# A change to a kernel

A Trainium2 kernel in Tile. Each change is traced through the code before it is run; then its result is given, and at the end why.

## The inputs

From the reference program:

~~~python
kernel_name = 'mk_conv_preact_d4_conv_nchw64_d0df46'
~~~

The reference program's inputs, by name, type and shape:

~~~text
x: float32 [4, 64, 256, 256]
L0_conv_w_in: float32 [384, 64]
L0_conv_w_dw: float32 [384, 1, 3, 3]
L0_conv_fft_filter: float32 [384, 1, 1, 8, 5]
L0_conv_w_out: float32 [64, 192]
L1_conv_kernel: float32 [64, 64, 3, 3]
L2_conv_core: float32 [64, 64, 1, 1]
L2_conv_periphery: float32 [8]
L2_conv_threshold: float32 [1]
L2_conv_scale: float32 [1]
L3_conv_weights1: float32 [64, 64, 16, 16, 2]
L3_conv_weights2: float32 [64, 64, 16, 16, 2]
~~~

## The kernel

This version passes the check below. Parts that the changes do not touch are left out, as marked.

~~~python
from contextlib import ExitStack
from itertools import count
import numpy as np
import concourse.bass as bass
import concourse.tile as tile
from concourse import mybir
from concourse._compat import with_exitstack
F32 = mybir.dt.float32
U32 = mybir.dt.uint32
AF = mybir.ActivationFunctionType
ALU = mybir.AluOpType
PSUM = bass.MemoryType.PSUM
DRAM = bass.MemoryType.DRAM
C = 64
HID = 192
PATCH = 8
# ... lines 17 to 19 left out
def _patch_kernel():
# ... lines 21 to 23 left out
    for kw in range(p // 2 + 1):
        edge = kw in (0, p // 2)
        for kh in range(p // 2 + 1 if edge else p):
# ... lines 27 to 31 left out
            rows.append(np.cos(ang).ravel())
            pick.append(sel.ravel())
            if not (edge and kh in (0, p // 2)):
                rows.append(np.sin(ang).ravel())
                pick.append(sel.ravel())
    fwd = np.array(rows)
    inv = np.linalg.inv(fwd)
    base = np.einsum("dr,r,rf->fdr", inv, fwd[:, 0], np.array(pick)).sum(-1).reshape(-1, p, p)
    i = np.arange(-p + 1, p + 2) % p
    return base[:, i[:, None], i[None, :]].reshape(base.shape[0], -1)
def _fno_dft(H, W):
    m = MODES
    kh = np.concatenate([np.arange(m), np.arange(-m, 0)])
# ... lines 45 to 49 left out
    ew = np.stack([np.concatenate([cw, -sw], 1), np.concatenate([sw, cw], 1)], 1)
# ... lines 51 to 54 left out
    iw = np.concatenate([ck * cw.T, -ck * sw.T], 0)
    return eh, ew, ei, np.concatenate([iw] * 4, 0)
def _constants(H, W):
# ... lines 58 to 63 left out
    half = np.arange(128) // C
    ones = half[:, None] == half[None, :]
    g32 = (np.arange(128) % 32) // (C // GROUPS)
    avg32 = (g32[:, None] == g32[None, :]) / np.sum(g32 == 0)
    chan = np.arange(128) % C
    sel32 = np.stack([np.arange(128)[:, None] + 32 * k == chan[None, :] for k in range(2)], 1)
    sel32[32:] = False
    out = {
        "c_ident": np.eye(128), "c_avg32": avg32, "c_sel32": sel32, "c_kext": _patch_kernel(), "c_avg": avg, "c_avgp": avgp, "c_avgx": avgx,
        "c_ones": ones, "c_eh": eh, "c_ew": ew, "c_ei": ei, "c_iw": iw,
    }
    return {k: np.ascontiguousarray(v, dtype=np.float32) for k, v in out.items()}
def _layouts(i):
    turn = np.arange(HID).reshape(-1, 2, 2).transpose(1, 0, 2).reshape(2, 3, 32)
# ... lines 78 to 84 stand in the diff
        "w_in": a["L0_conv_w_in"][by_block].T,
        "w_dw": a["L0_conv_w_dw"].reshape(2 * HID, 9)[order].reshape(3, 128, 9).transpose(1, 0, 2),
        "filt": a["L0_conv_fft_filter"].reshape(2 * HID, 40)[order].T,
        "w_out": a["L0_conv_w_out"].T[by_class],
        "k3": a["L1_conv_kernel"].transpose(1, 2, 3, 0),
        "core": a["L2_conv_core"].reshape(C, C).T,
        "peri": np.broadcast_to(a["L2_conv_periphery"], (128, 8)),
        "thr": np.broadcast_to(a["L2_conv_threshold"], (128, 1)),
        "scl": np.broadcast_to(a["L2_conv_scale"], (128, 1)),
        "wf": np.stack([a["L3_conv_weights1"], a["L3_conv_weights2"]])
# ... lines 95 to 98 left out
class _Net:
    def __init__(self, ctx, tc, a):
        self.tc, self.nc, self.a = tc, tc.nc, a
        self.B, _, self.H, self.W = a["x"].shape
        nc = self.nc
        cp = self.cp = ctx.enter_context(tc.tile_pool(name="const", bufs=1))
# ... lines 105 to 111 left out
        self.norms = []
# ... lines 113 to 124 left out
    def slot(self, k, name):
        return self.slots.tile([128, 11, self.W + 2], F32, tag=f"y{k}", name=name)
    def next_norms(self):
        for parts in list(self.norms):
            if next(parts, self) is self:
                self.norms.remove(parts)
    def stats_tile(self, name, n):
        return self.sp.tile([128, 72, 6], F32, tag="bst", name=name)[:, 0:n]
    def group_norm(self, *args):
        for _ in self.group_norm_parts(*args):
            pass
    def sums_parts(self, n, b, acc, c, size):
# ... lines 137 to 146 left out
        return self.group_norm_parts(n, b, aggregate)
    def group_norm_parts(self, n, b, bst, avg=None):
        same, moved = avg or (self.avg, self.avg)
        nc, sp = self.nc, self.sp
        mv = sp.tile([128, 2], F32, tag="mv", name=f"mv{n}_{b}")
        if callable(bst):
            bst(mv)
        else:
            nc.vector.bn_aggr(mv, bst.rearrange("p n s -> p (n s)"))
        yield
        ps = self.small(f"gn{n}_{b}")
        nc.tensor.matmul(ps[:, 0:1], same, mv[:, 0:1], start=True, stop=True)
        if moved is not same:
            nc.tensor.matmul(ps[:, 1:2], moved, mv[:, 0:1], start=True, stop=True)
        gm = sp.tile([128, 1], F32, tag="gm", name=f"gm{n}_{b}")
        nc.vector.tensor_copy(gm, ps[:, 0:1])
        d = sp.tile([128, 1], F32, tag="gd", name=f"gd{n}_{b}")
        nc.vector.tensor_sub(d, mv[:, 0:1], gm)
        q = sp.tile([128, 1], F32, tag="gq", name=f"gq{n}_{b}")
        nc.vector.scalar_tensor_tensor(q, d, d, mv[:, 1:2], ALU.mult, ALU.add)
        if moved is not same:
            nc.vector.tensor_copy(gm, ps[:, 1:2])
        yield
        ps2 = self.small(f"gv{n}_{b}")
        nc.tensor.matmul(ps2[:, 0:1], moved, q, start=True, stop=True)
        v = sp.tile([128, 1], F32, tag="gv", name=f"gvs{n}_{b}")
        nc.vector.tensor_scalar(v, ps2[:, 0:1], EPS, None, ALU.add)
        r, nb = self.r[n][:, b : b + 1], self.nb[n][:, b : b + 1]
        nc.gpsimd.tensor_tensor(r, v, self.mhalf, ALU.pow)
        nc.vector.scalar_tensor_tensor(nb, gm, -1.0, r, ALU.mult, ALU.mult)
    def group_norm32_parts(self, n, b, bst):
        nc, sp, avg, sel = self.nc, self.sp, self.avg32, self.sel32
        mv = sp.tile([128, 2, 2], F32, tag="mv2", name=f"mv{n}_{b}")
        for k in range(2):
            nc.vector.bn_aggr(mv[:, k, :], bst[:, k].rearrange("p n s -> p (n s)"))
# ... lines 182 to 205 left out
    def normalize(self, dst, src, n, b, p0=0, p1=128):
        self.nc.scalar.activation(
            dst, src, AF.Identity, bias=self.nb[n][p0:p1, b : b + 1], scale=self.r[n][p0:p1, b : b + 1]
        )
    def layer0(self, dst):
        with ExitStack() as ctx:
            self._layer0(ctx, dst)
    def _layer0(self, ctx, dst):
        tc, nc, a, B, H, W = self.tc, self.nc, self.a, self.B, self.H, self.W
        pool = lambda name, bufs, **k: ctx.enter_context(tc.tile_pool(name=name, bufs=bufs, **k))
        pp = pool("l0p", 1, space=PSUM)
        turn = count()
        def banks(name):
            return pp.tile([128, 2, 512], F32, tag=f"p{next(turn) % 4}", name=name)
        self.small = lambda name: banks(name)[:, 0, :]
        P = PATCH
        HW2 = W // 2
        NP = H // P
        HC = W // P // 2 + 1
        CW = 2 * HC
        NJ = H // 8
        Q = 32
        NC = 112
        PB = HID // 4
        NR = 11
        L = CW * NR
        NG = PB // 4
        halves = [slice(0, C), slice(C, 128)]
        quarters = [slice(k * Q, (k + 1) * Q) for k in range(4)]
        blocks = [(b, i0) for b in range(B) for i0 in range(-1, NP, NR)]
        NB, NI = len(blocks), len(blocks) // B
        cp = pool("l0c", 1)
        p_xn, p_x = pool("l0xn", NR + 1), pool("l0x", 4)
# ... lines 239 to 245 stand in the diff
            n = 4 * W // 512
            for i in range(n):
                nc.vector.bn_stats(bst[:, k * n + i, :], tf[:, i * 512 : (i + 1) * 512])
        new_bst0 = lambda b: self.sp.tile([128, NJ * 4 * W // 512, 6], F32, tag="bst0", name=f"bst0_{b}")
        ctx_a = ExitStack()
        p_a = ctx_a.enter_context(tc.tile_pool(name="l0a", bufs=1))
        p_s = ctx_a.enter_context(tc.tile_pool(name="l0as", bufs=7))
        filt, kext = self.load("filt", p_a), self.load("c_kext", p_a)
        wdw = self.load("w_dw", p_a)
        tab = p_a.tile([128, 6, 5, 225], F32, name="tab")
        kx = p_a.tile([128, 17, 17], F32, name="kx")
        def tables(t):
# ... lines 258 to 260 left out
            at = lambda y, x: kx[:, y : y + 15, x : x + 15]
            for y in range(3):
                w = lambda x: wdw[:, t, 3 * y + x : 3 * y + x + 1]
                o = lambda c: tab[:, y, c].rearrange("p (u v) -> p u v", v=15)
                nc.vector.tensor_scalar(o(0), at(y, 0), w(0), None, ALU.mult)
                nc.vector.tensor_scalar(o(1), at(y, 2), w(2), None, ALU.mult)
                nc.vector.scalar_tensor_tensor(o(2), at(y, 1), w(1), o(0), ALU.mult, ALU.add)
                nc.vector.scalar_tensor_tensor(o(3), at(y, 1), w(1), o(1), ALU.mult, ALU.add)
                nc.vector.scalar_tensor_tensor(o(4), at(y, 2), w(2), o(2), ALU.mult, ALU.add)
# ... lines 270 to 273 left out
        ROWS = {"own": {6: 3, 7: 0}, "next": {6: 2, 7: 4}}
        COLS = {"own": {6: 2, 7: 0}, "next": {6: 1, 7: 3}}
        def pieces():
# ... lines 277 to 279 left out
            for base, rk, ck in ((32, "own", "own"), (96, "own", "next"), (112, "next", "own"), (140, "next", "next")):
                for r in (6, 7):
                    for q in (6, 7):
                        out.append(((ROWS[rk][r], COLS[ck][q]), r, q, 1, 1, base + 2 * (r - 6) + q - 6, 1))
                if rk == "own":
                    for q in (6, 7):
                        out.append(((5, COLS[ck][q]), 0, q, 6, 1, base + 4 + q - 6, 2))
                if ck == "own":
                    for r in (6, 7):
                        out.append(((ROWS[rk][r], 4), r, 0, 1, 6, base + 16 + 6 * (r - 6), 1))
            out.append(full(5, 2, 4, 32 + 28))
            return out
        def weights(t, copies):
            for hh in range(2):
                T = p_a.tile([128, 4, 8, NC + Q], F32, tag=f"T{hh}", name=f"T_{t}_{hh}")
                nc.gpsimd.memset(T[:, :, :, 116:128], 0.0)
                for k, ((yr, xc), r, q, rn, qn, col, step) in enumerate(pieces()):
                    tb = tab[:, yr, xc]
                    dims = [(-15, 4), (-1, 8)] + ([(15, rn)] if rn > 1 else []) + ([(1, qn)] if qn > 1 else [])
                    s = bass.AP(
                        tensor=tb.tensor, offset=tb.offset + (r + 7 - 4 * hh) * 15 + q + 7, ap=[tb.ap[0]] + dims
                    )
                    n = rn * qn
                    d = T[:, :, :, col : col + (n - 1) * step + 1 : step]
                    if n == 1:
                        d = d.rearrange("p a b c -> p a (b c)")
                    copies[k % len(copies)](d, s)
                for h in range(2):
# ... lines 308 to 317 stand in the diff
        wo6 = cp.tile([128, C], F32, name="wo6")
        rows_of = lambda p: [
            (blocks[p][0], blocks[p][1] + t) for t in range(NR + 1) if 0 <= blocks[p][1] + t < NP
        ]
        def load_x(row, p_x=p_x):
            b, i = row
            x0[row] = p_x.tile([128, P, HW2], F32, tag="x", name=f"x0_{b}_{i}")
            for s in range(2):
                nc.sync.dma_start(x0[row][halves[s]], a["x"][b, :, P * i : P * i + P, s * HW2 : (s + 1) * HW2])
        def normalize_x(row):
            b, i = row
            xn = xns[row] = p_xn.tile([128, HW2 // P, P, P], F32, tag="xn", name=f"xn_{b}_{i}")
            self.normalize(
                xn.rearrange("p m r w -> p r m w"), x0.pop(row).rearrange("p r (m w) -> p r m w", w=P), 0, b
            )
        E1, O1, O2, E2 = 0, HC, 1, HC
        def expand(p, kb, t):
            b, i0 = blocks[p]
            ps = [banks(f"psu_{p}_{kb}_{t}_{s}") for s in range(2)]
            xn = xns[b, i0 + t]
            lo, hi = halves
            pairs = t % 2 == 0
            for k in range(2):
                for m in range(4):
                    n, at = 2 * (4 * k + m), slice(2 * PB * m, 2 * PB * (m + 1))
                    for s in range(2):
                        if pairs:
                            nc.tensor.matmul(
                                ps[s][:, k, at], xn[halves[s], n : n + 2].rearrange("p n r w -> p (n r w)"),
                                win[halves[s], kb, 0 : 2 * PB], start=True, stop=True,
                            )
                            continue
                        for odd in range(2):
                            nc.tensor.matmul(
                                ps[s][halves[1 - odd], k, at], xn[halves[s], n + odd].rearrange("p r w -> p (r w)"),
                                win[halves[s], kb, PB * (1 - odd) : PB * (3 - odd)], start=True, stop=True,
                            )
            at = lambda h, o: u[h, :, t * CW + o : t * CW + o + 8].rearrange("p c (s m) -> p c s m", s=2)
            for s, copy in enumerate((nc.scalar.copy, nc.vector.tensor_copy)):
                v = ps[s][:, :, 0 : 8 * PB].rearrange("p s (m c) -> p c s m", m=4)
                if pairs:
                    for h, o, k, c in ((lo, O1, lo, 0), (hi, O2, lo, PB), (lo, E1 + 1, hi, 0), (hi, E2 + 1, hi, PB)):
                        copy(at(h, 8 * s + o), v[k, c : c + PB])
                    continue
                copy(at(slice(0, 128), 8 * s + 1), v[:, 0:PB])
                copy(at(hi, 8 * s + E2 + 1), v[lo, PB:])
                copy(at(lo, 8 * s + O1), v[hi, PB:])
        def load_w(j):
# ... lines 366 to 374 stand in the diff
            v = u[halves[h], c]
            o, step = (((E1, O1 - E1), (O1, E1 + 1 - O1)), ((E2, O2 - E2), (O2, E2 + 1 - O2)))[h][right]
            return bass.AP(
                tensor=v.tensor, offset=v.offset + down * CW + o, ap=[v.ap[0], [CW, NR], [step, 2], [1, HC]]
            )
        def convolve(p, kb, g):
            ps = [banks(f"pc_{p}_{kb}_{g}_{k}") for k in range(2)]
            G = NG * kb + g
            w = wl[p * (HID // 8) + G // 2]
            out = lambda lo, m, k, h: ps[k][lo : lo + m, h, 0:L].rearrange("p (i x j) -> p i x j", i=NR, x=2)
            for k in range(2):
# ... lines 386 to 392 stand in the diff
                for k in range(2):
                    for c in range(2):
# ... lines 395 to 401 stand in the diff
            h = p_h.tile([128, 2, L], F32, tag="h", name=f"h_{p}_{kb}_{g}")
            for k in range(2):
                nc.scalar.activation(h[:, k], ps[k][:, 0, 0:L], AF.Gelu)
                nc.vector.tensor_mul(h[:, k], h[:, k], ps[k][:, 1, 0:L])
# ... lines 406 to 504 stand in the diff
                nc.sync.dma_start(t[halves[s]], src_t[b, :, j, s])
        def next_stats(b, j):
            if b not in bst0s:
                bst0s[b] = new_bst0(b)
            input_stats(st.pop((b, j)), j, bst0s[b])
            if j == NJ - 1:
                self.norms.append(self.group_norm_parts(0, b, bst0s.pop(b)))
        ordered = tc.manual_schedule(
            engines={
                mybir.EngineType.PE, mybir.EngineType.DVE, mybir.EngineType.Activation, mybir.EngineType.SP
            }
        )
        with ordered:
# ... lines 518 to 520 left out
            parts = {}
            def first_stats(k):
                if k >= NJ:
                    return
                t = parts[k] = p_s.tile([128, 4, W], F32, tag="x", name=f"st_{k}")
                nc.sync.dma_start(t.rearrange("p r w -> p (r w)"), flat[:, 4 * W * k : 4 * W * (k + 1)])
            for s in range(2):
                nc.sync.dma_start(win[halves[s]], a["w_in"].rearrange("c (k n) -> c k n", k=4))
                nc.sync.dma_start(wo6[halves[s]], a["w_out"][128:HID])
            nc.sync.dma_start(wo1, a["w_out"][0:128])
# ... lines 531 to 533 left out
            for k in range(NJ):
# ... lines 535 to 537 left out
                input_stats(parts.pop(k), k, bst0)
                first_stats(k + 7)
            rows = rows_of(0)
            for row in rows[:7]:
                load_x(row, p_s)
            for row in rows[7:11]:
                load_x(row)
            for j in range(3):
                load_w(j)
            self.group_norm(0, 0, bst0, avgs)
            for k, row in enumerate(rows):
# ... lines 549 to 555 stand in the diff
            sources = [[p_1, p_6, p_r]]
            rows_u = u[:, :, 0 : (NR + 1) * CW].rearrange("p c (t w) -> p c t w", w=CW)
            lo, hi = halves
            nc.gpsimd.memset(rows_u[lo, :, :, E1], 0.0)
            nc.gpsimd.memset(rows_u[lo, :, :, O1 + HC - 1], 0.0)
            nc.gpsimd.memset(rows_u[hi, :, :, 0], 0.0)
# ... lines 562 to 584 stand in the diff
                b, i0 = blocks[p]
                rows = rows_of(p)
                after = rows_of(p + 1) if p + 1 < NB else []
                fresh = [row for row in after if row not in xns]
                for t in (0, NR):
                    if not 0 <= i0 + t < NP:
                        nc.gpsimd.memset(rows_u[:, :, t], 0.0)
                nk = [] if b + 1 >= B else list(range(p % NI * NJ // NI, (p % NI + 1) * NJ // NI))
                loaded = []
                for kb in range(4):
# ... lines 595 to 600 stand in the diff
                            load_w(p * (HID // 8) + G // 2 + 3)
# ... lines 602 to 609 stand in the diff
                                    for k in loaded[: 1 if nk else 2]:
                                        next_stats(b + 1, loaded.pop(0))
                                if nk:
                                    k = nk.pop(0)
                                    load_stats(b + 1, k)
                                    loaded.append(k)
                            if kb == 2 and g == NG - 1:
                                for row in fresh[:4]:
                                    load_x(row)
                        elif 0 <= g - 1 < len(fresh):
# ... lines 620 to 623 left out
                for row in rows:
                    if row not in after:
                        xns.pop(row)
    def layer1(self, src, dst):
        with ExitStack() as ctx:
            self._layer1(ctx, src, dst)
    def _layer1(self, ctx, src, dst):
        tc, nc, a, B, H, W = self.tc, self.nc, self.a, self.B, self.H, self.W
# ... lines 632 to 635 left out
        turn = count()
        def pair(name):
            return pp.tile([128, 2, 512], F32, tag=f"p{next(turn) % 4}", name=name)
# ... lines 639 to 641 left out
        halves = [slice(0, C), slice(C, 128)]
        xns = [self.slot(2, f"xn1_{k}")[:, 0:10] for k in range(2)]
# ... lines 644 to 646 left out
        NI = len(its)
        xt, ts, ms, sums, outs, acc, folded = ({} for _ in range(7))
        def load(n):
            if n >= NI:
                return
            b, r0 = its[n]
            x = xt[n] = self.slot(n % 2, f"x1_{n}")[:, 0:10, 0:W]
            for s in range(2):
                top = r0 + 8 * s - 1
                i0, i1 = max(0, -top), min(10, H - top)
                nc.sync.dma_start(x[halves[s], i0:i1], src[b][:, top + i0 : top + i1, :])
# ... lines 658 to 660 left out
        for s in range(2):
            nc.sync.dma_start(wk[halves[s]], a["k3"])
        gs = [wk[:, 0]] + [cp.tile([128, 3, C], F32, name=f"wg{k}") for k in range(2)] + [wk[:, 2]]
        side = cp.tile([128, 3, C], F32, name="wside")
        nc.vector.tensor_add(side, wk[:, 0], wk[:, 2])
        for g, op in ((gs[1], nc.vector.tensor_add), (gs[2], nc.vector.tensor_sub)):
            op(g, side, wk[:, 1])
            nc.vector.tensor_scalar(g, g, 0.5, None, ALU.mult)
        half = cp.tile([128, C], F32, name="half")
        for s in range(2):
            nc.vector.tensor_scalar(half[halves[s]], self.ident[halves[s], halves[s]], 0.5, None, ALU.mult)
        junk = cp.tile([128, 2, 4, W], F32, name="junk")
        def fold(b):
# ... lines 674 to 678 left out
            nc.vector.scalar_tensor_tensor(w[:, 0], half, t[:, 0:1], gs[1][:, 1], ALU.mult, ALU.add)
            nc.vector.tensor_scalar(w[:, 1], half, t[:, 0:1], None, ALU.mult)
            nc.vector.tensor_sub(w[:, 1], gs[2][:, 1], w[:, 1])
            folded[b] = t[:, 1:2], w
        def normalize(n):
            if n >= NI:
                return
            b, r0 = its[n]
            x, xn = xt.pop(n), xns[n % 2]
            i0, i1 = 0, 10
            if r0 == 0:
                i0 = 1
# ... lines 691 to 697 left out
            self.normalize(xn[:, i0:i1, 1:W1], x[:, i0:i1], 1, b)
        def transform(n, *which):
            if n >= NI:
# ... lines 701 to 713 left out
        def product(n, i):
            m = ms[n, i] = pair(f"m{i}_{n}")
            w = [gs[i][:, dx] for dx in range(3)]
            if i in (1, 2):
                w[1] = folded[its[n][0]][1][:, i - 1]
            for dx in range(3):
                for s in range(2):
                    for j in range(2):
                        nc.tensor.matmul(
                            rows2(m)[halves[j], s], w[dx][halves[s]],
                            ts[n][halves[s], i, 2 * j : 2 * j + 2, dx : dx + W],
                            start=(dx == 0), stop=(dx == 2),
                        )
        def fetch(n):
            t = sums[n, 1] = p_s.tile([128, 2, 512], F32, tag="s1", name=f"s1_{n}")
            nc.scalar.activation(t, ms.pop((n, 1)), AF.Identity, bias=folded[its[n][0]][0])
        def middle(n):
            m1, m2 = sums.pop((n, 1)), ms.pop((n, 2))
# ... lines 732 to 734 left out
        def result(n, i):
# ... lines 736 to 738 left out
            nc.vector.tensor_add(
                outs[n][:, :, r : r + 3 : 2], rows2(ms.pop((n, i))), rows2(sums.pop((n, i)))
            )
        def finish(n):
# ... lines 743 to 745 left out
            o = outs.pop(n)
# ... lines 747 to 754 left out
            v = dst[b][:, r0 : r0 + 16, :].rearrange("c (s j r) w -> j c s r w", s=2, j=2)
            for j in range(2):
                nc.gpsimd.dma_start(v[j], o[halves[j]])
            if r0 + 16 == H:
                self.norms.append(self.sums_parts(2, b, acc.pop(b), acc.pop(("c", b)), H * W // 2))
# ... lines 760 to 763 left out
        ):
# ... lines 765 to 767 left out
            for n in range(NI):
# ... lines 769 to 782 left out
                ts.pop(n)
            finish(NI - 1)
    def layer2(self, src, dst):
        with ExitStack() as ctx:
            self._layer2(ctx, src, dst)
    def _layer2(self, ctx, src, dst):
        tc, nc, a, B, H, W = self.tc, self.nc, self.a, self.B, self.H, self.W
        pool = lambda name, bufs, **k: ctx.enter_context(tc.tile_pool(name=name, bufs=bufs, **k))
        cp, p_q = pool("l2c", 1), pool("l2q", 5)
        p_z, p_m, p_s, p_r = pool("l2z", 1), pool("l2m", 2), pool("l2s", 4), pool("l2r", 3)
        p_d, pp = pool("l2d", 1), pool("l2p", 1, space=PSUM)
        turn = count()
        def pair(name):
            return pp.tile([128, 2, 512], F32, tag=f"p{next(turn) % 4}", name=name)
        self.small = lambda name: pair(name)[:, 0, :]
        rows2 = lambda t: t.rearrange("p z (r w) -> p z r w", r=2)
        Q = 32
        W1 = W + 1
        halves = [slice(0, C), slice(C, 128)]
        quarters = [slice(k * Q, (k + 1) * Q) for k in range(4)]
        z = p_z.tile([128, 2, 10, W + 2], F32, name="z")
        its = [(b, r0) for b in range(B) for r0 in range(0, H, 32)]
        NI = len(its)
        xt, xn, rt, q, masks, sels, po, bst = ({} for _ in range(8))
        def load(n, g, s, ins=None):
            if n >= NI:
                return
            b, r0 = its[n]
            if s == 0:
                xt[n, g] = self.slot(((2 * n + g) % 3) % 2, f"x2_{n}_{g}")[:, 0:10, 0:W]
            top = r0 + 16 * g + 8 * s - 1
            i0, i1 = max(0, -top), min(10, H - top)
            d = nc.sync.dma_start(xt[n, g][halves[s], i0:i1], src[b][:, top + i0 : top + i1, :])
# ... lines 816 to 820 left out
        xns = [self.slot(k, f"xn2_{i}")[:, 0:10] for i, k in enumerate((2, 2, 1))]
        for t in xns + [z[:, 0], z[:, 1]]:
            nc.gpsimd.memset(t[:, :, 0 : W + 2 : W1], 0.0)
        ones = cp.tile([128, Q], F32, name="ones")
# ... lines 825 to 829 left out
        for s in range(2):
            nc.sync.dma_start(wc[halves[s]], a["core"])
        eye = cp.tile([128, Q], F32, name="eye2")
        nc.vector.tensor_copy(eye, self.ident[:, 0:Q])
        for k in range(1, 4):
            nc.vector.tensor_add(eye, eye, self.ident[:, k * Q : (k + 1) * Q])
        wp = cp.tile([128, 8, Q], F32, name="wp")
# ... lines 837 to 844 left out
        def load_r(n, h, g, ins=None):
            if n >= NI:
                return
            if g == 0:
                rt[n, h] = p_r.tile([128, 2, 2, 2 * W], F32, tag="r", name=f"r2_{n}_{h}")
            for j in range(4):
                d = nc.sync.dma_start(rt[n, h][quarters[j], g], outer(src, n, h, j)[:, g])
                if ins:
                    self.after(d, ins)
        def normalize(n, g):
            if n >= NI:
                return
            b, r0 = its[n]
            x = xt.pop((n, g))
            t = xn[n, g] = xns[(2 * n + g) % 3]
            i0, i1 = 0, 10
            if r0 == 0 and g == 0:
                i0 = 1
# ... lines 863 to 868 left out
            self.normalize(t[:, i0:i1, 1:W1], x[:, i0:i1], 2, b)
        def differ(n, g, k):
            if n >= NI:
                return
            t = xn[n, g]
            rows, cols, p0, p1 = (
# ... lines 875 to 881 left out
            nc.vector.tensor_sub(d, p0, p1)
            nc.scalar.activation(d, d, AF.Square)
        parts = ((0, 0, 1), (0, 0, 0), (1, 1, 0), (1, 0, 0), (2, 1, 1), (2, 0, 0), (3, 1, 0), (3, 0, 1))
        def divergence(n, g, loads={}):
            if n >= NI:
                return
            ps = rows2(pair(f"div_{n}_{g}"))
            for m, (k, r, o) in enumerate(parts):
                for h in range(2):
                    for j in range(4):
                        ins = nc.tensor.matmul(
                            ps[quarters[j], h], ones[halves[h]],
                            q[n, g, k][halves[h], r + 2 * j : r + 2 * j + 2, o : o + W],
                            start=(m == 0), stop=(m == 7), tile_position=(h * C, j * Q),
                        )
                for f, args in loads.get(m, ()):
                    f(*args, ins)
            for k in range(4):
                del q[n, g, k]
            po["d", n, g] = ps
        def compare(n, g, *steps):
            if n >= NI:
                return
            if "d" in steps:
                d = q["d", n, g] = p_d.tile([128, 2, 2 * W], F32, tag="d", name=f"d_{n}_{g}")
                nc.scalar.activation(rows2(d), po.pop(("d", n, g)), AF.Identity, bias=nthr)
            if "m" in steps:
                d = q.pop(("d", n, g))
                m = masks[n, g] = p_m.tile([128, 2, 2 * W], F32, tag=f"m{g}", name=f"m_{n}_{g}")
                nc.vector.tensor_scalar(m, d, scl, 0.0, ALU.mult, ALU.is_gt)
        def convolve(n):
            if n >= NI:
                return
            for k in range(5):
                ps = rows2(pair(f"psz_{n}_{k}"))
                for h in range(2):
                    for g in range(2):
                        nc.tensor.matmul(
                            ps[halves[g], h], wc[halves[h]], xn[n, g][halves[h], 2 * k : 2 * k + 2, 1:W1],
                            start=True, stop=True, tile_position=(h * C, g * C),
                        )
                nc.scalar.copy(z[:, :, 2 * k : 2 * k + 2, 1:W1], ps)
        def tap(ps, w, n, h, dy, dx, **flags):
            for g in range(2):
                for k in range(2):
                    i = 2 * g + k
                    for j in range(4):
                        ins = nc.tensor.matmul(
                            rows2(ps[g])[quarters[j], k], w[quarters[i]],
                            z[quarters[i], h, 2 * j + dy : 2 * j + dy + 2, dx : dx + W],
                            tile_position=(i * Q, j * Q), **flags,
# ... lines 933 to 940 left out
        def periphery(n, h, loads={}):
            ps = po["o", n, h] = [pair(f"one_{n}_{h}_{g}") for g in range(2)]
            for k, (dy, dx) in enumerate(taps):
                ins = tap(ps, wp[:, k], n, h, dy, dx, start=(k == 0), stop=(k == 7))
                for f, args in loads.get(k, ()):
                    f(*args, ins)
        def select(n, h):
            ps = po.pop(("o", n, h))
# ... lines 949 to 951 left out
        def add_residual(n, h):
            for g in range(2):
                r = rt[n, h][:, g]
                nc.vector.tensor_add(r, r, sels.pop((n, h, g)))
            for j in range(4):
                for g in range(2):
                    nc.gpsimd.dma_start(outer(dst, n, h, j)[:, g], rt[n, h][quarters[j], g])
        def statistics(n, h, *gs):
            b, r0 = its[n]
            if b not in bst:
                bst[b] = self.stats_tile(f"bst3_{b}", H // 4).rearrange("p (k n) s -> p k n s", k=2)
            r = rt[n, h]
            for g in gs:
                for k in range(2):
                    nc.vector.bn_stats(bst[b][:, k, r0 // 8 + 2 * g + h, :], r[:, g, k])
            if r0 + 32 == H and h == 1 and 1 in gs:
                self.norms.append(self.group_norm32_parts(3, b, bst.pop(b)))
# ... lines 969 to 972 left out
        ):
# ... lines 974 to 983 left out
            for g in range(2):
                load_r(0, 0, g)
                normalize(1, g)
            for n in range(NI):
# ... lines 988 to 999 left out
                periphery(n, 1, {0: [(load_r, (n, 1, 0))], 3: [(load_r, (n, 1, 1))]})
# ... lines 1001 to 1008 left out
                divergence(n + 1, 1, {1: [(load_r, (n + 1, 0, 0))], 5: [(load_r, (n + 1, 0, 1))]})
# ... lines 1010 to 1016 left out
                for h in range(2):
                    rt.pop((n, h))
                for g in range(2):
                    masks.pop((n, g), None)
                    xn.pop((n, g), None)
    def layer3(self, src, dst):
        with ExitStack() as ctx:
            self._layer3(ctx, src, dst)
    def _layer3(self, ctx, src, dst):
        tc, nc, a, B, H, W = self.tc, self.nc, self.a, self.B, self.H, self.W
        pool = lambda c, name, bufs, **k: c.enter_context(tc.tile_pool(name=name, bufs=bufs, **k))
        M = MODES
        NH, NW = H // 128, W // 128
        CC, NK = 4, 2
        NX, NY = 8, 5
        turn = count()
        def load(b, c0, name, x=None):
            if x is None:
                k = next(turn) % NX
                if k < 6:
                    x = self.slot(k % 3, name).rearrange("p r w -> p (r w)")[:, 0 : CC * NH * W]
# ... lines 1038 to 1040 left out
            nc.sync.dma_start(
                x.rearrange("p c n w -> p c (n w)"),
                src[b][c0 : c0 + CC].rearrange("c (p n) w -> p c (n w)", n=NH),
# ... lines 1044 to 1046 left out
        parts = [(B - 1, c0) for c0 in range(C - NX * CC, C, CC)]
        parts += [(b, c0) for b in (B - 1, *range(B - 1)) for c0 in range(0, C, CC) if (b, c0) not in parts]
        again, bigs = {}, []
        def load_again(i, pool=None):
            k, (b, c0) = (i - NX) % (NX + NY), parts[i]
            name, x = f"x4_{b}_{c0}", None
# ... lines 1053 to 1056 left out
            elif k < NY:
                x = pool.tile([128, CC, NH, W], F32, tag="x", name=name)
            again[i] = load(b, c0, name, x)
        first = {c0: load(0, c0, f"x3_0_{c0}") for c0 in range(0, NX * CC, CC)}
# ... lines 1061 to 1067 left out
        halves = [slice(0, C), slice(C, 128)]
        with ExitStack() as c2:
            p_w = pool(c2, "l3w", 2)
# ... lines 1071 to 1073 left out
            wts, xs = {}, {}
            self.small = lambda name: ps_m.tile([128, 512], F32, tag="m", name=name)
            def load_w(k0):
                wt = wts[k0] = p_w.tile([128, 2, NK, M * C], F32, tag="w", name=f"wt_{k0}")
                nc.sync.dma_start(wt, a["wf"][:, :, k0 : k0 + NK])
            NG = C // CC
            ahs, ms, xws = {}, {}, {}
            ah_of = lambda b, n: ahs[b][n].rearrange("p (s g k r) c -> p g r k s c", s=2, g=4, k=4)
            def along_h(b, c0):
                x = first.pop(c0, None) if b == 0 else None
                x = xs[b, c0] = x or load(b, c0, f"x3_{b}_{c0}")
                ps = ps_a.tile([128, 2, W], F32, tag="a", name=f"psa_{b}_{c0}")
                for n in range(NH):
                    for j in range(2):
                        nc.tensor.matmul(
                            ps[halves[j]], eh[:, n, :], x[:, 2 * j : 2 * j + 2, n, :],
# ... lines 1090 to 1109 left out
            def along_w(b):
                psx = ps_x.tile([128, 4, 128], F32, tag="x", name=f"psx_{b}")
                for n in range(NW):
                    for ri in range(2):
                        for g in range(4):
                            nc.tensor.matmul(
# ... lines 1116 to 1118 left out
                                tile_position=(0, 32 * g),
# ... lines 1120 to 1143 left out
            groups = [(b, c0) for b in range(B) for c0 in range(0, C, CC)]
# ... lines 1145 to 1163 left out
            for k0 in range(0, M, NK):
                if k0 + NK < M and k0 > 0:
                    load_w(k0 + NK)
                wt = wts[k0]
# ... lines 1168 to 1180 left out
        with ExitStack() as c2:
# ... lines 1182 to 1196 left out
            for i, (b, c0) in enumerate(parts):
# ... lines 1198 to 1206 left out
                for o0 in range(c0, c0 + CC, 4):
# ... lines 1208 to 1215 left out
                    for o in range(4):
                        q = slice(32 * o, 32 * o + 32)
                        psy = ps_y.tile([128, NH, W], F32, tag="y", name=f"psy3_{b}_{o0}_{o}")
                        for n in range(NH):
                            nc.tensor.matmul(
                                psy[:, n, :], z[q, n], iw[q, :], start=True, stop=True,
                                tile_position=(32 * o, 0),
# ... lines 1223 to 1236 left out
    net.slots = ctx.enter_context(tc.tile_pool(name="slot", bufs=2))
# ... lines 1238 to 1240 left out
def kernel(**inputs):
    import concourse.bacc as bacc
    from concourse.bass_utils import run_bass_kernel_spmd
    B, _, H, W = inputs["x"].shape
# ... lines 1245 to 1255 left out
~~~

## The check

Each version is built for the chip and then run in the instruction-level simulator with its race detector on. The run must end, and the outputs must be finite and agree with the reference within bounds. A version can fail by a data race, a semaphore race, a deadlock, NaN or inf, wrong values, a read of memory that it has not written, or a refusal by the build. The simulator fills memory that was never written with NaN and refuses most reads of bytes that still belong to an earlier tile. Tile gives a tile its slot at its first write; tiles of one tag take their slots in the order in which the code first writes them, while other ready work may be reordered; a deadlock over slots is found when the kernel is built.

## Change 1, to the kernel above

~~~diff
--- before.py
+++ after.py
@@ -78,7 +78,7 @@
     order = np.stack([turn, HID + turn]).transpose(2, 0, 1, 3).ravel()
     n = HID // 4
     by_block = np.concatenate([np.r_[k : k + n, HID + k : HID + k + n, k : k + n] for k in range(0, HID, n)])
-    by_class = np.concatenate([turn[:, 0:2].ravel(), turn[:, 2].ravel()])
+    by_class = np.concatenate([turn[0, 2], turn[1].ravel(), turn[0, 0:2].ravel()])
     a = {k: np.asarray(v) for k, v in i.items()}
     out = {
         "x": a["x"],
@@ -239,7 +239,7 @@
         p_w, p_h = pool("l0w", 4), pool("l0h", 4)
         dr = ctx.enter_context(tc.tile_pool(name="l0d", bufs=1, space=DRAM))
         p_g = ctx.enter_context(tc.tile_pool(name="l0g", bufs=2, space=DRAM))
-        wts = [dr.tile([2, 64, 2, Q, NC], F32, name=f"wt{t}") for t in range(HID // C)]
+        wts = [dr.tile([2, 64, Q, 2, NC], F32, name=f"wt{t}") for t in range(HID // C)]
         src_t = a["x"].rearrange("b c (j s r) w -> b c j s r w", r=4, s=2)
         def input_stats(t, k, bst):
             tf = t.rearrange("p r w -> p (r w)")
@@ -308,10 +308,11 @@
                     for k, cols in ((0, [(0, 0, C), (C, 96, NC - C)]), (1, [(0, Q, NC)])):
                         for n0, c0, n in cols:
                             nc.gpsimd.dma_start(
-                                wts[t][h, 32 * hh : 32 * hh + 32, k, :, n0 : n0 + n].rearrange("i c n -> c i n"),
+                                wts[t][h, 32 * hh : 32 * hh + 32, :, k, n0 : n0 + n].rearrange("i c n -> c i n"),
                                 T[quarters[2 * h + k], :, :, c0 : c0 + n].rearrange("p a b n -> p (a b) n"),
                             )
         xns, x0, wl, st, gs, bst0s, bst1, loads, rts = ({} for _ in range(9))
+        tasks = []
         xr = lambda v: v.rearrange("c (i r) w -> r c i w", r=P)
         win = cp.tile([128, 4, 3 * PB], F32, name="win")
         wo1 = cp.tile([128, C], F32, name="wo1")
@@ -366,9 +367,9 @@
             p, k = divmod(j, HID // 8)
             if p >= NB:
                 return
-            w = wl[j] = p_w.tile([128, 2, 4, NC], F32, tag="w", name=f"w_{j}")
+            w = wl[j] = p_w.tile([128, 4, 2, NC], F32, tag="w", name=f"w_{j}")
             nc.sync.dma_start(
-                w, wts[k // 8][:, :, :, 4 * (k % 8) : 4 * (k % 8) + 4].rearrange("h i k c n -> (h i) k c n")
+                w, wts[k // 8][:, :, 4 * (k % 8) : 4 * (k % 8) + 4].rearrange("h i c k n -> (h i) c k n")
             )
         UNITS = ((64, 16, 0, 1), (80, 28, 1, 0), (108, 4, 1, 1))
         def cells(h, c, down, right):
@@ -386,7 +387,7 @@
                 for c in range(2):
                     for h in range(2):
                         nc.tensor.matmul(
-                            out(C * c, C, k, h), w[halves[h], k, 2 * (G % 2) + c, 0:C], cells(h, 4 * g + 2 * k + c, 0, 0),
+                            out(C * c, C, k, h), w[halves[h], 2 * (G % 2) + c, k, 0:C], cells(h, 4 * g + 2 * k + c, 0, 0),
                             start=True, stop=False, tile_position=(h * C, c * C), skip_group_check=True,
                         )
             for n, (c0, m, down, right) in enumerate(UNITS):
@@ -395,7 +396,7 @@
                         q = C * c + Q * (1 - k)
                         for h in range(2):
                             nc.tensor.matmul(
-                                out(q, m, k, h), w[halves[h], k, 2 * (G % 2) + c, c0 : c0 + m],
+                                out(q, m, k, h), w[halves[h], 2 * (G % 2) + c, k, c0 : c0 + m],
                                 cells(h, 4 * g + 2 * k + c, down, right),
                                 start=False, stop=(n == 2), tile_position=(h * C, q), skip_group_check=True,
                             )
@@ -406,99 +407,102 @@
             if p not in gs:
                 gs[p] = p_g.tile([2, HID // 2, 2 * Q, L], F32, tag="g", name=f"g_{p}")
             nc.gpsimd.dma_start(gs[p][:, 2 * G : 2 * G + 2].rearrange("k c p l -> (c p) k l"), h)
-        def planes(r):
+        def plane(k, r, q):
             if r < 5:
-                return [(0, 6 * r, 0, 6), (1, 4 + 2 * r, 6, 2)]
-            if r == 5:
-                return [(0, 30, 0, 2), (1, 28, 2, 4), (1, 14, 6, 2)]
-            return [(1, 16 + 6 * (r - 6), 0, 6), (1, 2 * (r - 6), 6, 2)]
+                x, at = (0, 6 * r + q) if q < 6 else (1, 4 + 2 * r + q - 6)
+            elif r == 5:
+                x, at = (0, 30 + q) if q < 2 else (1, 28 + q - 2) if q < 6 else (1, 14 + q - 6)
+            else:
+                x, at = (1, 16 + 6 * (r - 6) + q) if q < 6 else (1, 2 * (r - 6) + q - 6)
+            return (x ^ k) * Q + at
         def rows_in(p, r):
             b, i0 = blocks[p]
             lo, hi = (max(0, -i0), NR) if r < P - 1 else (0, min(NR, NP - 1 - i0))
-            return lo, hi, i0 + lo + (r == P - 1), (r + 1) % P
-        def load_g(p, r, half):
-            pools, queues = sources[p == NB - 1], (nc.sync, (nc.sync, nc.scalar)[p == NB - 1])
-            g1 = pools[0].tile([128, 4, L], F32, tag="g1", name=f"g1_{p}_{r}_{half}")
-            g6 = pools[1].tile([128, 2, L], F32, tag="g6", name=f"g6_{p}_{r}_{half}")
-            loads[p, r, half] = g1, g6
-            q0 = 4 * half
-            for x, p0, q, n in planes(r):
-                part = lambda lo, m: (max(q, lo), min(q + n, lo + m))
-                for k in range(2):
-                    at = (x ^ k) * Q + p0 - q
-                    lo, hi = part(q0, 4)
-                    if lo < hi:
-                        queues[k].dma_start(g1[halves[k], lo - q0 : hi - q0], gs[p][k, 0:C, at + lo : at + hi])
-                    for s in range(2):
-                        lo, hi = part(q0 + 2 * s, 2)
-                        if lo < hi:
-                            queues[k].dma_start(
-                                g6[quarters[2 * s + k], lo - q0 - 2 * s : hi - q0 - 2 * s],
-                                gs[p][k, C : HID // 2, at + lo : at + hi],
-                            )
-        def load_r(p, r):
-            lo, hi, j0, rr = rows_in(p, r)
-            rt = rts[p, r] = sources[p == NB - 1][2].tile([128, NR, HW2], F32, tag="r", name=f"r_{p}_{r}")[:, 0 : hi - lo]
+            return lo, hi, i0 + (r == P - 1), (r + 1) % P
+        def load_g(p, n):
+            if not (0 <= p < NB and n < 16):
+                return
+            rr, q0 = (2 * (n // 4), 2 * (n // 4) + 1), 2 * (n % 4)
+            last = p == NB - 1
+            pools, queues = sources[last], (nc.sync, (nc.sync, nc.scalar)[last])
+            g1 = pools[0].tile([128, 2, 2 * L], F32, tag="g1", name=f"g1_{p}_{n}")
+            g6 = pools[1].tile([128, 2, L], F32, tag="g6", name=f"g6_{p}_{n}")
+            loads[p, n] = g1, g6
+            parts = [(g1[Q:128], 1, slice(0, HID // 2), q0, 2), (g1[0:Q], 0, slice(C, HID // 2), q0, 2)]
+            parts += [(g6[halves[q]], 0, slice(0, C), q0 + q, 1) for q in range(2)]
+            for at, (dst_, k, pairs, q, m) in enumerate(parts):
+                first, second = (plane(k, r, q) for r in rr)
+                v = gs[p][k, pairs, first]
+                ap = lambda ap: bass.AP(tensor=v.tensor, offset=v.offset, ap=[v.ap[0], *ap])
+                if second > first:
+                    queues[at % 2].dma_start(dst_, ap([[(second - first) * L, 2], [1, m * L]]))
+                    continue
+                for x, at_ in enumerate((first, second)):
+                    v = gs[p][k, pairs, at_]
+                    queues[at % 2].dma_start(dst_[:, x], ap([[1, m * L]]))
+        def load_r(p, n):
+            if not (0 <= p < NB and n < P // 2):
+                return
+            rt = rts[p, n] = sources[p == NB - 1][2].tile([128, NR, W], F32, tag="r", name=f"r_{p}_{n}")
             for s in range(2):
-                nc.sync.dma_start(
-                    rt[halves[s]], xr(a["x"][blocks[p][0]])[rr][:, j0 : j0 + hi - lo, s * HW2 : (s + 1) * HW2]
-                )
-        def load_half(p, r, half):
-            if 0 <= p < NB and r < P:
-                if half == 0:
-                    load_r(p, r)
-                load_g(p, r, half)
-        def project(p, r, half):
+                lo, hi, j0, rr = rows_in(p, 2 * n + s)
+                nc.sync.dma_start(rt[halves[s], lo:hi], xr(a["x"][blocks[p][0]])[rr][:, j0 + lo : j0 + hi])
+        def split(lo, hi):
+            out = [(k, min(2, hi - k)) for k in range(lo, hi, 2)]
+            if len(out) < (NR + 1) // 2:
+                out[-1:] = [(hi - 2, 1), (hi - 1, 1)]
+            return out
+        def project(p, n):
             b, i0 = blocks[p]
-            lo, hi, j0, rr = rows_in(p, r)
-            m = hi - lo
-            po, rt = banks(f"po_{p}_{r}_{half}"), rts[p, r]
-            n = m * 16
-            def moving(g, bank, s, x):
-                at = lambda q: (O1 + 8 * s, E1 + 1 + 8 * s)[x] if q < 7 else (E1 + 8 * s, O1 + 8 * s)[x]
-                o, d = at(2 * bank), at(2 * bank + 1) - at(2 * bank)
-                return bass.AP(
-                    tensor=g.tensor, offset=g.offset + lo * CW + o, ap=[g.ap[0], [L + d, 2], [CW, m], [1, 8]]
-                )
-            out = lambda bank, s, x: po[halves[s], bank, 0 : 2 * n].rearrange(
-                "p (q i j x) -> p x q i j", q=2, i=m, x=2
-            )[:, x]
-            g1, g6 = loads.pop((p, r, half))
-            for k in range(2):
-                for x in range(2):
-                    for s in range(2):
-                        nc.tensor.matmul(
-                            out(k, s, x), wo1, moving(g1[:, 2 * k], 2 * half + k, s, x),
-                            start=(x == 0), stop=False, skip_group_check=True,
-                        )
-            for x in range(2):
-                for k in range(2):
-                    for s in range(2):
-                        nc.tensor.matmul(
-                            out(k, s, x), wo6[halves[k]],
-                            moving(g6[halves[k], 0], 2 * half + k, s, x),
-                            start=False, stop=True, tile_position=(k * C, s * C), skip_group_check=True,
-                        )
-            rv = rt.rearrange("p i (j w) -> p w (i j)", w=P)
-            pv = po[:, 0:2, 0 : 2 * n].rearrange("p b (k n) -> p b k n", k=2)
-            if half == 0:
-                v = rv[:, 1:5].rearrange("p (b k) n -> p b k n", k=2)
-                nc.vector.tensor_add(v, v, pv)
-                return
-            v = rv[:, 5:7]
-            nc.vector.tensor_add(v, v, pv[:, 0])
-            v = bass.AP(tensor=rv.tensor, offset=rv.offset + 7, ap=[rv.ap[0], [-7, 2], rv.ap[2]])
-            nc.vector.tensor_add(v, v, pv[:, 1])
+            k, q0 = n // 4, 2 * (n % 4)
+            po, rt = banks(f"po_{p}_{n}"), rts[p, k]
+            g1, g6 = loads.pop((p, n))
+            for q in range(2):
+                for s in range(2):
+                    nc.tensor.matmul(
+                        po[halves[s], q, 0:L], wo1, g1[:, s, q * L : (q + 1) * L],
+                        start=True, stop=False, skip_group_check=True,
+                    )
+            for q in range(2):
+                for s in range(2):
+                    nc.tensor.matmul(
+                        po[halves[s], q, 0:L], wo6[halves[q]], g6[halves[q], s],
+                        start=False, stop=True, tile_position=(q * C, s * C), skip_group_check=True,
+                    )
+            sides = [(halves[s], *rows_in(p, 2 * k + s)) for s in range(2)]
+            if sides[0][1:3] == sides[1][1:3]:
+                groups = [(slice(0, 128), *sides[0][1:3])]
+            else:
+                groups = [side[:3] for side in sides]
+            for q in range(2):
+                even, odd = (O1, E1 + 1) if q0 + q < 7 else (E1, O1)
+                for h, lo, hi in groups:
+                    v, m = po[h, q], hi - lo
+                    v = bass.AP(
+                        tensor=v.tensor, offset=v.offset + lo * CW + even,
+                        ap=[v.ap[0], [CW, m], [odd - even, 2], [1, W // P // 2]],
+                    )
+                    o = rt[h, lo:hi].rearrange("p i (j x w) -> p w i x j", x=2, w=P)[:, (q0 + q + 1) % P]
+                    nc.vector.tensor_add(o, o, v)
+            if n % 4 < 3:
+                return
+            for side in sides:
+                h, lo, hi, j0, rr = side
+                nc.gpsimd.dma_start(xr(dst[b])[rr][:, j0 + lo : j0 + hi], rt[h, lo:hi])
             if b not in bst1:
                 bst1[b] = (self.stats_tile(f"bst1_{b}", 72), count())
             bst, slot = bst1[b]
-            for k in range(0, m, 4):
-                v = rt[:, k : min(k + 4, m)].rearrange("p i w -> p (i w)")
-                nc.vector.bn_stats(bst[:, next(slot), :], v)
-            if p % NI == NI - 1 and r == P - 1:
-                self.norms.append(self.group_norm_parts(1, b, bst))
-            for s in range(2):
-                nc.gpsimd.dma_start(xr(dst[b])[rr][:, j0 : j0 + m, s * HW2 : (s + 1) * HW2], rt[halves[s]])
+            def stats(at, chunks):
+                for h, (i, m) in chunks:
+                    nc.vector.bn_stats(bst[h, at, :], rt[h, i : i + m].rearrange("p i w -> p (i w)"))
+            chunks = zip(*([(h, c) for c in split(lo, hi)] for h, lo, hi in groups))
+            tasks.extend((stats, next(slot), c) for c in chunks)
+            if p % NI == NI - 1 and n == 15:
+                tasks.append((lambda *x: self.norms.append(self.group_norm_parts(1, b, bst)), 0, 0))
+        def task(n=1):
+            for _ in range(min(n, len(tasks))):
+                f, *args = tasks.pop(0)
+                f(*args)
         def load_stats(b, j):
             t = st[b, j] = p_x.tile([128, 4, W], F32, tag="x", name=f"st{b}_{j}")
             for s in range(2):
@@ -549,7 +553,7 @@
                 normalize_x(row)
             ctx_a.close()
             p_1, p_6 = (pool(n, 2, side="right") for n in ("l0g1", "l0g6"))
-            p_r = pool("l0r", 2, side="right")
+            p_r = pool("l0r", 1, side="right")
             ctx_u = ExitStack()
             u = ctx_u.enter_context(tc.tile_pool(name="l0u", bufs=1))
             u = u.tile([128, PB, (NR + 1) * CW + 2], F32, name="u")
@@ -562,23 +566,28 @@
             nc.gpsimd.memset(rows_u[hi, :, :, E2], 0.0)
             nc.gpsimd.memset(u[:, :, (NR + 1) * CW :], 0.0)
             for p in range(NB + 1):
-                units = iter([(r, half) for r in range(P) for half in range(2)] if p > 0 else [])
-                ahead = 1
+                units = iter(range(16) if p > 0 else [])
+                ahead = 2
                 if p == NB:
                     ctx_u.close()
-                    sources.append([pool("l0g1e", 6), pool("l0g6e", 6), pool("l0re", 3)])
-                    ahead = 3
-                for r in range(ahead):
-                    for half in range(2):
-                        load_half(p - 1, r, half)
+                    sources.append([pool("l0g1e", 6), pool("l0g6e", 6), pool("l0re", 2)])
+                    ahead = 6
+                    for n in range(2):
+                        load_r(p - 1, n)
+                for n in range(ahead):
+                    load_g(p - 1, n)
                 def unit():
-                    at = next(units, None)
-                    if at:
-                        project(p - 1, *at)
-                        load_half(p - 1, at[0] + ahead, at[1])
+                    n = next(units, None)
+                    if n is not None:
+                        project(p - 1, n)
+                        load_g(p - 1, n + ahead)
                 if p == NB:
-                    for k in range(2 * P):
+                    for n in range(16):
                         unit()
+                        if n % 4 == 1 and n > 4:
+                            load_r(p - 1, n // 4 + 1)
+                        task(4)
+                    task(len(tasks))
                     while self.norms:
                         self.next_norms()
                     break
@@ -595,6 +604,9 @@
                     for t in range(NR + 1):
                         if 0 <= i0 + t < NP:
                             expand(p, kb, t)
+                        task()
+                        if t == 8:
+                            load_r(p - 1, kb)
                     for g in range(NG):
                         G = NG * kb + g
                         if g % 2 == 0:
@@ -602,8 +614,10 @@
                         convolve(p, kb, g)
                         if g < NG - 1:
                             self.next_norms()
-                        if g in (1, 4, 7, 10):
+                        if g in (0, 3, 6, 9):
                             unit()
+                        else:
+                            task(2)
                         if kb < 3:
                             if g % 3 == 0:
                                 if len(loaded) == 2 or not nk:
~~~

### Trace

1. The diff, hunk by hunk.
 - `by_class`: reorders the rows of `w_out`, hence of `wo1` and `wo6`.
 - `wts`: `[2,64,2,Q,NC]` becomes `[2,64,Q,2,NC]`; the T store, `load_w` and two matmul operands follow. `tasks` is a new Python list.
 - `plane` replaces `planes`; `load_g(p,n)` has a new `g1` of `[128,2,2L]`; `load_r(p,n)` loads a full-width `[128,NR,W]`.
 - `project(p,n)`: half s is now row class r=2k+s, and `po` banks hold all L columns. Statistics are deferred into `tasks`.
 - `l0r` goes from 2 buffers to 1, and `l0re` from 3 to 2.
 - The driver loop: new units, `ahead`, `task` calls, and `load_r` at `t == 8`.

2. Class order. Does `wo1` line up with `g1`? `turn` is (2,3,32). The new order is turn[0,2] (32 rows), turn[1] (96), then turn[0,0:2] (64). `g1[0:Q]` takes k=0, pairs 64..95, which is turn[0,2]. `g1[Q:128]` takes k=1, pairs 0..95, which is turn[1]. Each half of `g6` takes k=0, pairs 0..63, which matches `wo6`, loaded into both halves. All 192 channels occur once.

3. The `wts` layout. The store selects `:, k, n0:n0+n`, giving (i,c,n), and rearranges to (c,i,n) as before. `load_w` merges h and i with stride Q·2·NC under 64·Q·2·NC, which is mergeable, and keeps (c,k,n). Readers use `w[halves[h], 2*(G%2)+c, k, ...]`. Columns 0..63 and 64..111 for k=0, and 0..111 for k=1, are all written, so no unwritten weight is read.

4. Planes. `load_g` reads two consecutive planes with `[1, m * L]`. Are q0 and q0+1 adjacent for even q0? r<5: 6r+q for q to 5, then 4+2r and the next one. r=5: 30,31; 28..31 in x=1; 14,15. r≥6: 16+6(r-6)+q, then 2(r-6) and the next. No pair crosses a boundary. These are the removed `planes` numbers.
 For rows (4,5), q0=2, k=1: first is 32+26=58 and second is 28, so `second > first` is false and two DMAs run, each `[96][2L]` into `dst_[:, x]`. For k=0: 26 and 60, one strided DMA of `[n,2,mL]`. The generator is unpacked before anything changes, so its late binding is harmless.

5. The product. The passing `[128,2,512]` layers and their two-row banks give W=256; with 72 stat slots H=256. Then NP=32, HC=17, CW=34, L=374, under 512. For each (q,s), `start=True` goes to bank q, half s; then `wo6` accumulates there. Could one group's start clear another's bits? The Trainium skill's PSUM page puts the cleared region at the bank times the quadrants written. The four groups differ in bank or half, so none touches another.

6. Unpacking `po`. For q<7 even=17, odd=1; the old `moving` used O1+8s and E1+1+8s, 8 patches for each half of columns, so 16 consecutive j from these starts are the same cells. For q=7, E1 and O1 swap, as before. Pixel column `(q0+q+1) % P` gives 1..7, then 0, equal to the old `rv[:,1:5]`, `rv[:,5:7]` and [7,0]. The largest column is 340+17+15=372<374. Operands are one PSUM and one SBUF input, legal for VectorE.

7. Rows. Blocks start at -1, 10, 21. i0=-1, r<7: lo=1, hi=11, j0=-1, source rows 0..9. r=7: lo=0, hi=11, j0=0, target row class 0. i0=21, r=7: lo=0, hi=10, j0=22, rows 22..31. Is an unloaded `rt` row read? Load, add, store and statistics use the same lo:hi for each half; differing halves take two `groups`. No.

8. Statistics slots. `split(0,11)` gives six chunks; `split(1,11)` and `split(0,10)` give five, and the last becomes two single rows, so six. `zip` therefore drops nothing. Per batch 3·4·6=72, the size of the tile, each record written in both halves. A chunk is at most 2·256=512 elements, the size of the `input_stats` chunk. Row totals per partition are equal: 10+11+11 and 11+11+10 for the last pair. Each record's halves may hold different counts; totals agree at aggregation.

9. `rt` with one buffer: can `load_r` be issued before the old tile's deferred statistics, leaving SP waiting for work behind it? In kb, `project` n=4kb+3 runs at g=9 and queues six tasks. g=10 and 11 run four. Next kb's t=0 and t=1 run the other two, t=2 the norm task if there is one; `load_r` comes at t=8. The first unit of that kb is at g=0, later. The same holds from one block to the next, since `task()` is outside the row test. SP then waits only for earlier DVE reads and the GpSimd store, whose inputs were issued already. No cycle.

10. `l0g1` with two buffers: `load_g(n+2)` follows `project(n)`, whose slot it takes. At a block's start n=0 and n=1 follow the prior block's n=14 and 15.

11. The tail p=NB. `ahead=6` matches six buffers. `load_r` 0 and 1 fill `l0re`. At n=5 row pair 2 replaces pair 0, whose six tasks ran at n=3 and n=4, where `task(4)` runs twice. At n=5 the load precedes that trip's task call, but none of pair 0 remains. Can leftovers from the previous block push them back? Two or three leftovers are gone at n=0. At n=9 pair 1's tasks ran at n=7 and 8. `project(8)` finds pair 2 loaded. After the loop `task(len(tasks))` empties the list, and the norms follow.

12. Space after `ctx_u.close()`: u is 48·410·4=78720 B. The new pools are 6·5984 + 6·3008 (2992 padded to 32) + 2·11264 = 76480 B. They fit in what u leaves. `l0r` stays 11264 B.

13. Norm order. Norm 1 of a batch is appended by a task early in the next block; its `bn_aggr` comes at the first `next_norms`, g=0, before the next batch's first statistics after g=9. The shared `bst` tag is thus read before reuse.

14. Forecast. Every changed place closes. The riskiest access is the reload of the single `rt` buffer, closed by the task calls in t=0..7 before `if t == 8: load_r(p - 1, kb)`. The left-out lines hold some residual risk; the expected outcome is a pass.

Verdict before the run: it passes the check (chance of passing: 83 in 100).

### Result

The version passed the check. It also gave the right result on a Trainium2 chip.

## Why change 1 passed

A near version deadlocked:

~~~text
DeadlockException: Deadlock detected!
Tile r_0_1_5539 (needed by I-5540, InstDMACopy from kernel.py::449) is waiting for a slot of tag 'r' of pool 'l0r' (bufs=1); all of that tag's slots are held by r_0_0_4559.
Tile pc_1_1_3_1_5797 (needed by I-5802, InstMatmult from kernel.py::389) is waiting for a slot of tag 'p1' of pool 'l0p' (bufs=1); all of that tag's slots are held by po_0_4_5736.
If the tiles on a line above must be live at the same time, raise bufs= for their tag or give some of them another tag.
  line 1265, in kernel: with tile.TileContext(nc) as tc:
~~~

From that version to this one:

~~~diff
--- before.py
+++ after.py
@@ -605,4 +605,5 @@
                         if 0 <= i0 + t < NP:
                             expand(p, kb, t)
+                        task()
                         if t == 8:
                             load_r(p - 1, kb)
@@ -614,8 +615,8 @@
                         if g < NG - 1:
                             self.next_norms()
-                        if g in (1, 4, 7, 10):
+                        if g in (0, 3, 6, 9):
                             unit()
                         else:
-                            task()
+                            task(2)
                         if kb < 3:
                             if g % 3 == 0:
~~~

The fragile place is the single `rt` buffer, `p_r = pool("l0r", 1, side="right")`. `load_r` for the next row pair needs the slot, which is held until the deferred `stats` of the old pair have read it.

In this version `project` with n=3 runs at g=9 and queues six tasks. `task(2)` at g=10 and g=11 runs four, and the added `task()` runs the last two at t=0 and t=1. All precede `if t == 8:` and `load_r(p - 1, kb)`.

In the near version the unit came at g=10. One `task()` ran at g=11 and one at g=0 of the next kb, so four remained when `project` n=4 came at g=1. Its `tensor_add` into r_0_1 precedes those four on the ordered VectorE, and r_0_1 waits for the slot held by r_0_0. The message names both: r_0_1 waits for r_0_0's slot, and pc_1_1_3_1 (kb=1, g=3) waits for po_0_4, the output of that unit. The link through VectorE is likely, since the message does not name it.

The deciding rule comes from the code's order together with the message: with one buffer, the old tile's last reader must be written before any work on the same ordered engine that needs its successor.

The trace in hindsight. The forecast was right, and step 9 decided it: its counts (four tasks at g=10 and 11, two at t=0 and t=1, the norm task at t=2) recount correctly. Step 11 is slightly off: "Two or three leftovers are gone at n=0". Entering the tail, exactly two remain, because block NB-2 is not the last of its image and adds no norm task; `task(4)` at n=0 still clears them. The byte sums of step 12 recount to 78720 and 76480. Step 8's "totals agree at aggregation" rested on its row totals per partition; how `bn_aggr` treats one partition's records of different counts was left open. The passing result settles that doubt for this version, as the chip run also gave the right values.

To carry over. When a change cuts a tile tag to one buffer and defers reads of that tile into a task queue, count the tasks drained before both the reload and the first ordered instruction that needs the new tile, for every trip including the block boundary.
